# A change to a kernel

A Trainium2 kernel in raw Bass. Each change is traced through the code before it is run; then its result is given, and at the end why.

## The inputs

From the reference program:

~~~python
kernel_name = 'mk_gnn_ffn_d2_gnn_r16_4999b5'
~~~

The reference program's inputs, by name, type and shape:

~~~text
x: float32 [3125, 256]
src: int32 [100000]
dst: int32 [100000]
edge_attr_128: float32 [100000, 128]
L0_gnn_Wn: float32 [256, 256]
L0_gnn_bn: float32 [256]
L0_gnn_We: float32 [256, 128]
L0_gnn_be: float32 [256]
L0_gnn_attn: float32 [1, 1, 256]
L0_ffn_Wr: float32 [256, 8]
L0_ffn_W1s: float32 [256, 1024]
L0_ffn_b1s: float32 [1024]
L0_ffn_W2s: float32 [1024, 256]
L0_ffn_b2s: float32 [256]
L0_ffn_W1p: float32 [8, 256, 1024]
L0_ffn_b1p: float32 [8, 1024]
L0_ffn_W2p: float32 [8, 1024, 256]
L0_ffn_b2p: float32 [8, 256]
L1_gnn_W1: float32 [256, 1024]
L1_gnn_att_src1: float32 [4, 256]
L1_gnn_att_dst1: float32 [4, 256]
L1_gnn_b1: float32 [1024]
L1_gnn_gn_w: float32 [1024]
L1_gnn_gn_b: float32 [1024]
L1_gnn_gn_ms: float32 [1024]
L1_gnn_W2: float32 [1024, 256]
L1_gnn_att_src2: float32 [1, 256]
L1_gnn_att_dst2: float32 [1, 256]
L1_gnn_b2: float32 [256]
L1_ffn_router_w: float32 [8, 256]
L1_ffn_w1: float32 [8, 256, 256]
L1_ffn_b1: float32 [8, 256]
L1_ffn_w2: float32 [8, 256, 256]
L1_ffn_b2: float32 [8, 256]
~~~

## The kernel

This version passes the check below. Parts that the changes do not touch are left out, as marked.

~~~python
from contextlib import ExitStack
import concourse.bass as bass
from concourse import mybir
F32 = mybir.dt.float32
BF16 = mybir.dt.bfloat16
F16 = mybir.dt.float16
I32 = mybir.dt.int32
ALU = mybir.AluOpType
ACT = mybir.ActivationFunctionType
AX_X = mybir.AxisListType.X
P = 128
BIG = 1.0e30
N_NODES = 3125
D = 256
KD = D // P
NT = -(-N_NODES // P)
# ... lines 17 to 20 left out
EW = EC * P
ER = -(-N_EDGES // EW)
# ... lines 23 to 27 left out
DB = 16
# ... lines 29 to 31 left out
def linked(eng, sem, start=0):
# ... lines 33 to 40 left out
        self.nc, self.ctx, self.sems, self.tag = nc, ctx, sems, tag
    def sb(self, name, shape, dt=F32):
        return self.ctx.enter_context(self.nc.sbuf_tensor(f"{self.tag}_{name}", shape, dt))
    def ps(self, name, shape, dt=F32):
        return self.ctx.enter_context(self.nc.psum_tensor(f"{self.tag}_{name}", shape, dt))
    def sem(self, name):
        s = self.nc.alloc_semaphore(f"{self.tag}_{name}")
        self.sems.append(s)
        return s
def at(i, n=1):
    return bass.ds(i, n)
def wait_alone(eng, sem, value):
    eng.wait_ge(sem, value)
    eng.nop(nofuse=True)
# ... lines 55 to 62 left out
        k = Names(nc, ctx, sems, "load")
# ... lines 64 to 84 left out
def project_nodes(nc, sems, tag, X, ident, weights, width, finish, xT_all=None):
# ... lines 86 to 99 left out
        turned_ready, xT_ready = k.sem("turned_ready"), k.sem("xT_ready")
# ... lines 101 to 187 left out
        ends = k.sb("ends", [1, 2])
# ... lines 189 to 195 left out
        step, dst_ready, lo_ready = k.sem("step"), k.sem("dst_ready"), k.sem("lo_ready")
        ready, turned_ready, copied = k.sem("ready"), k.sem("turned_ready"), k.sem("copied")
        below_ready, count_ready, stored = k.sem("below_ready"), k.sem("count_ready"), k.sem("stored")
# ... lines 199 to 293 left out
        bias = k.sb("bias", [P, KD])
# ... lines 295 to 302 left out
            turned_ready, copied = ki.sem("turned_ready"), ki.sem("copied")
# ... lines 304 to 349 left out
AT_ONCE = 16
# ... lines 351 to 378 left out
        sel_step, step = k.sem("sel_step"), k.sem("step")
        score_ready, turned_ready, copied = k.sem("score_ready"), k.sem("turned_ready"), k.sem("copied")
# ... lines 381 to 385 left out
        top = k.sb("top", [ER, EW])
        ends = k.sb("ends", [ER, 2])
# ... lines 388 to 392 left out
        part = [k.sb(f"part{n}", [ER, EW]) for n in range(3)]
# ... lines 394 to 554 left out
RING = 16
def edge_matrices(nc, sems, g, X):
    with ExitStack() as ctx:
# ... lines 558 to 574 left out
        agg_kept, step, new_step = k.sem("agg_kept"), k.sem("step"), k.sem("new_step")
        stored, cleared = k.sem("stored"), k.sem("cleared")
# ... lines 577 to 590 left out
        def _(dve):
            link = linked(dve, step)
            nc.vector.memset(zeros[:, :], 0.0).then_inc(zeroed, 1)
            def hot(b, c, item):
                slot = item % RING
# ... lines 596 to 610 left out
        def _(pool):
            nc.gpsimd.memset(AT[:, :, :], 0.0).then_inc(AT_clear, 1)
            nc.gpsimd.memset(no_rows[:, :], 0.0).then_inc(AT_clear, 1)
            def weigh(b, c, item):
                slot = item % RING
                wait_alone(pool, hot_ready, item + 1)
                nc.gpsimd.tensor_tensor(lane[:, at(slot), 1:4, :].rearrange("p o n l -> p (o n) l"),
                                        lane[:, at(slot), 0, :].to_broadcast([P, 3, P]),
                                        g.PT[:, at(c), :].rearrange("p o (n u) -> p (o n) u", u=1).to_broadcast([P, 3, P]),
                                        ALU.mult).then_inc(weighted_ready, 1)
            all_items(pool, weigh)
        @block.tensor
        def _(pe):
# ... lines 624 to 631 left out
            with pe.Fori(0, NT) as i:
                first = bound(pe, i * SUB)
                for s in range(SUB):
                    cb, wb = cbank[s % 2], wbank[s % 2]
                    def add(b, c, item):
                        slot = item % RING
# ... lines 638 to 661 left out
        def _(act):
# ... lines 663 to 666 left out
            with act.Fori(0, NT) as i:
                act.wait_ge(stored, i * 16 + 16)
                for s in range(SUB):
# ... lines 670 to 673 left out
                    mine = bass.ds(s * DB, DB)
# ... lines 675 to 682 left out
        def _(sp):
# ... lines 684 to 689 left out
            sp.sem_inc(stored, 32)
            with sp.Fori(0, NT) as i:
                sp.wait_ge(counts_ready, i * SUB + SUB)
                sp.wait_ge(stored, i * 16 + 32)
                sp.dma_start(g.ct[at(i), :, :].rearrange("o p w -> (o p) w"),
                             counts[:, at(i % 2), :].rearrange("p o w -> p (o w)")).then_inc(stored, 16)
            sp.wait_ge(stored, 32 + NT * 16)
H1 = 4
SLOPE1 = 0.2
def gnn1_tables(nc, sems, g, X, a):
    with ExitStack() as ctx:
        k = Names(nc, ctx, sems, "tab1")
        wa = k.sb("wa", [P, KD, 2 * H1])
        with ExitStack() as inner:
# ... lines 704 to 708 left out
            loaded, step, turned_ready = ki.sem("loaded"), ki.sem("step"), ki.sem("turned_ready")
            block = inner.enter_context(nc.Block())
            @block.sync
            def _(sp):
                sp.dma_start(g.W1[:, :, :], a["L1_gnn_W1"].rearrange("(k p) n -> p k n", p=P)).then_inc(loaded, 16)
                for n, name in enumerate(("L1_gnn_att_src1", "L1_gnn_att_dst1")):
# ... lines 715 to 718 left out
            def _(dve):
                link = linked(dve, step)
                dve.wait_ge(loaded, 64)
                for n in range(2):
                    for c in range(KD):
                        link(nc.vector.tensor_tensor(prod[:, :, :], att[n][:, :, :],
                                                     g.W1[:, c, :].rearrange("p (h c) -> p h c", h=H1), ALU.mult))
# ... lines 726 to 729 left out
                dve.wait_ge(turned_ready, 1)
                nc.vector.tensor_copy(g.b1c[:, :], turned[:, 0:H1 * KD])
            @block.tensor
            def _(pe):
                pe.wait_ge(loaded, 64)
                nc.tensor.transpose(turned[:, 0:H1 * KD], b1rows[:, :],
                                    g.ident[0:H1 * KD, 0:H1 * KD]).then_inc(turned_ready, 1)
        def finish(i, psum, xn):
            nc.vector.tensor_copy(g.XN[:, at(i), 0:D], xn)
            return nc.vector.tensor_copy(g.AL[:, at(i), :], psum[:, 0:2 * H1])
        project_nodes(nc, sems, "ln1", X, g.ident, lambda c: wa[:, c, :], 2 * H1, finish)
    rows_of(nc, sems, "rows1", g, g.AL, 2 * H1, g.al_rows)
def rows_of(nc, sems, tag, g, table, n, dram):
    with ExitStack() as ctx:
# ... lines 744 to 746 left out
        turned_ready, copied, stored = k.sem("turned_ready"), k.sem("copied"), k.sem("stored")
        block = ctx.enter_context(nc.Block())
        @block.tensor
        def _(pe):
            for j in range(n):
                if j >= 2:
                    pe.wait_ge(copied, j - 1)
                nc.tensor.transpose(turned[j % 2][:, 0:P], table[:, :, j], g.ident[:, :]).then_inc(turned_ready, 1)
        @block.scalar
        def _(act):
            for j in range(n):
                act.wait_ge(turned_ready, j + 1)
                nc.scalar.activation(row[:, j, :], turned[j % 2][:, 0:P], ACT.Copy).then_inc(copied, 1)
        @block.sync
        def _(sp):
            for j in range(n):
# ... lines 763 to 782 stand in the diff
        aggT = [k.sb(f"aggT{b}", [P, D]) for b in range(2)]
        h1t = k.sb("h1t", [P, H1 * KD, P])
        absT = k.ps("absT", [P, 4096], BF16)
# ... lines 786 to 805 stand in the diff
            return flat(t, half).rearrange("p (t d) -> p t d", d=P)
# ... lines 807 to 859 stand in the diff
                act.wait_ge(rd_ready, i * UN + h + 1)
                if not early:
                    act.wait_ge(turned_ready, i * UN + h - 1)
                nc.scalar.activation(aggn[h % 2][:, :], agg[h % 2][:, 0:D], ACT.Copy,
                                     scale=rd[:, h % 2:h % 2 + 1]).then_inc(s_ready, 1)
            def copy_turned(i, h, early):
                act.wait_ge(turned_ready, i * UN + h + 1)
                if not early:
                    act.wait_ge(out_ready, i * UN + h)
                nc.scalar.activation(aggT[h % 2][:, :], fin[:, 0:D], ACT.Copy).then_inc(t_ready, 1)
            def keep_out(i, h, first_tile):
                act.wait_ge(out_ready, i * UN + h + 1)
                if h == 0 and not first_tile:
                    act.wait_ge(stored, i * 16)
                for c in range(KD):
                    j = h * KD + c
# ... lines 876 to 930 stand in the diff
                n = i * UN + h
                pe.wait_ge(A_ready, n * 2 + 1)
                if not early:
                    pe.wait_ge(s_ready, n - 1)
                for t in range(NT):
                    if t == halves[1].start:
                        if middle is not None:
                            middle()
                        pe.wait_ge(A_ready, n * 2 + 2)
                    last = nc.tensor.matmul(agg[h % 2][:, 0:D + 1], A[h % 2][:, t, :], g.XN[:, t, :],
                                            start=(t == 0), stop=(t == NT - 1))
                last.then_inc(head_done, 1)
            def turn_sums(i, h, before=2):
                n = i * UN + h
                pe.wait_ge(s_ready, n + 1)
                if before > 0:
                    pe.wait_ge(t_ready, n)
                if before > 1:
                    pe.wait_ge(o_ready, n - 1)
                for c in range(KD):
                    last = nc.tensor.transpose(fin[:, c * P:(c + 1) * P], aggn[h % 2][:, c * P:(c + 1) * P],
                                               g.ident[:, :])
                last.then_inc(turned_ready, 1)
            def times_w1(i, h, early):
                n = i * UN + h
                pe.wait_ge(t_ready, n + 1)
                if not early:
                    pe.wait_ge(o_ready, n)
                for o in range(KD):
                    for c in range(KD):
                        last = nc.tensor.matmul(fin[:, D + o * P:D + (o + 1) * P],
                                                g.W1[:, c, (h * KD + o) * P:(h * KD + o + 1) * P],
# ... lines 963 to 974 stand in the diff
                        turn_sums(i - 1, H1 - 1)
                    if h >= 2:
# ... lines 977 to 984 stand in the diff
            times_w1(NT - 1, H1 - 1, False)
        @block.vector
# ... lines 987 to 1020 stand in the diff
                    dve.wait_ge(e_ready, n * 2 + part + 1)
                    if not early and part == 0:
# ... lines 1023 to 1029 stand in the diff
                n = i * UN + h
                dve.wait_ge(head_done, n + 1)
# ... lines 1032 to 1062 stand in the diff
H_IN = 4
SQ_PARTS = 4
ACT_J = 5
def normalise_hidden(nc, sems, g, a):
    J = H1 * KD
    with ExitStack() as ctx:
        k = Names(nc, ctx, sems, "norm")
        hT = k.sb("hT", [P, NT, J, P])
# ... lines 1071 to 1082 left out
        scale = k.sb("scale", [P, J])
        bias = k.sb("bias", [P, J])
# ... lines 1085 to 1088 left out
        names = "dve_sq loaded sum_ready turned_ready step shift_ready sq_ready var_ready std_ready scale_ready n_ready p_ready p_taken sq_step"
        (dve_sq, loaded, sum_ready, turned_ready, step, shift_ready, sq_ready, var_ready, std_ready, scale_ready, n_ready,
         p_ready, p_taken, sq_step) = (k.sem(n) for n in names.split())
        block = ctx.enter_context(nc.Block())
        @block.sync
        def _(sp):
            for n, name in enumerate(("L1_gnn_gn_w", "L1_gnn_gn_b", "L1_gnn_gn_ms")):
                sp.dma_start(par_rows[n * J:(n + 1) * J, :], a[name].rearrange("(j p) -> j p", p=P)).then_inc(loaded, 16)
            sp.dma_start(w2[:, :, 0:D], a["L1_gnn_W2"].rearrange("(j p) n -> p j n", p=P)).then_inc(loaded, 16)
            for n, name in enumerate(("L1_gnn_att_src2", "L1_gnn_att_dst2")):
# ... lines 1099 to 1104 left out
        def _(dve):
            link = linked(dve, step)
            dve.wait_ge(loaded, 96)
            for n in range(2):
                link(nc.vector.tensor_tensor(prod[:, :, :], w2[:, :, 0:D],
                                             att[n][:, :].rearrange("p (o c) -> p o c", o=1).to_broadcast([P, J, D]),
                                             ALU.mult))
                link(nc.vector.tensor_reduce(w2[:, :, D + n:D + n + 1], prod[:, :, :], AX_X, ALU.add))
            dve.wait_ge(turned_ready, 1)
# ... lines 1114 to 1124 left out
            nc.vector.tensor_scalar(shift[:, :], shift[:, :], -1.0, None, ALU.mult).then_inc(shift_ready, 1)
            dve.wait_ge(shift_ready, 1)
            n = 0
            for j in range(ACT_J, J):
                for part, (t0, t1, width) in enumerate(((0, 8, P), (8, 16, P), (16, NT - 1, P), (NT - 1, NT, N_LAST))):
                    half = prod[:, :, :].rearrange("p (b j) c -> p b (j c)", b=2)[:, n % 2, :]
                    mine = half[:, 0:(t1 - t0) * width]
# ... lines 1132 to 1136 left out
                    nc.vector.tensor_tensor_reduce(out=mine, in0=mine, in1=mine, scale=1.0, scalar=0.0, op0=ALU.mult,
                                                   op1=ALU.add, accum_out=sq[:, part, j:j + 1]).then_inc(dve_sq, 1)
# ... lines 1139 to 1142 left out
            nc.vector.tensor_scalar(var[:, :], var[:, :], 1.0 / N_NODES, 1e-5, ALU.mult, ALU.add).then_inc(var_ready, 1)
# ... lines 1144 to 1147 left out
            nc.vector.tensor_tensor(bias[:, :], bias[:, :], par[:, 1, :], ALU.add).then_inc(scale_ready, 1)
# ... lines 1149 to 1155 left out
        def _(act):
            act.wait_ge(shift_ready, 1)
            n = 0
            for j in range(ACT_J):
                for part, (t0, t1, width) in enumerate(((0, NT // 2, P), (NT // 2, NT - 1, P), (NT - 1, NT, N_LAST))):
# ... lines 1161 to 1163 left out
                    last = nc.scalar.activation(out, hT[:, t0:t1, j, 0:width], ACT.Square, bias=shift[:, j:j + 1],
                                                accum_out=sq[:, part, j:j + 1])
# ... lines 1166 to 1191 left out
CBUF = 5
def gat_single(nc, sems, g, X, a):
    halves = (slice(0, NT // 2 + 1), slice(NT // 2 + 1, NT))
    with ExitStack() as ctx:
        k = Names(nc, ctx, sems, "gat2")
        als = k.sb("als", [P, NT * P])
        b2row = k.sb("b2row", [P, D])
        C = k.sb("C", [P, CBUF, NT * P])
        ar = k.sb("ar", [P, CBUF, P])
        work = [k.sb(f"work{b}", [P, NT * P]) for b in range(2)]
        A = [k.sb(f"A{b}", [P, NT, P]) for b in range(2)]
        absent = k.sb("absent", [P, NT * P], BF16)
        junk = k.sb("junk", [P, NT * P], BF16)
        mx = k.sb("mx", [P, 1])
        m = k.sb("m", [P, 1])
        m_row = k.sb("m_row", [P, P])
        m_diag = k.sb("m_diag", [P, P])
        rd = k.sb("rd", [P, 2])
        absT = k.ps("absT", [P, 4096], BF16)
# ... lines 1211 to 1218 left out
        def tiles(eng, body):
            for i in range(3):
                body(i, i % 2)
            with strides_from(eng, 3, NT - 4, PAIR) as i:
                for u in range(PAIR):
                    body(i + u, (3 + u) % 2)
            for i in range(NT - 4, NT):
                body(i, i % 2)
        def near_end(i, ahead):
            return isinstance(i, int) and i + ahead >= NT
        def slot(i):
            return at(i % CBUF)
        def flat(t, half):
            return t[:, half.start * P:half.stop * P]
        def by_tile(t, half):
            return flat(t, half).rearrange("p (t d) -> p t d", d=P)
        @block.sync
        def _(sp):
            sp.dma_start(als[:, :], every_lane(g.al_rows[0], NT * P)).then_inc(rows_in, 16)
            sp.dma_start(b2row[:, :], every_lane(a["L1_gnn_b2"], D)).then_inc(rows_in, 16)
            def load(i):
                sp.dma_start(C[:, slot(i), :].rearrange("p o n -> p (o n)"),
                             g.ct[at(i), :, :].rearrange("o p n -> p (o n)")).then_inc(c_in, 16)
                sp.dma_start(ar[:, slot(i), :].rearrange("p o d -> p (o d)"),
                             every_lane(g.al_rows[1, bass.ds(i * P, P)], P)).then_inc(c_in, 16)
            def body(i, b):
                if near_end(i, 4):
                    return
                if not (isinstance(i, int) and i < 1):
                    sp.wait_ge(A_ready, i * 2)
                sp.wait_ge(c_in, i * 32 + 128)
                load(i + 4)
# ... lines 1251 to 1256 left out
        def _(pool):
            def body(i, b):
                if not (isinstance(i, int) and i < 2):
                    wait_alone(pool, A_ready, i * 2 - 2)
                wait_alone(pool, c_in, i * 32 + 32)
                for half in halves:
                    shape = [P, half.stop - half.start, P]
                    nc.gpsimd.tensor_tensor(by_tile(work[b], half), g.AL[:, half, 0:1].to_broadcast(shape),
                                            ar[:, slot(i), :].to_broadcast(shape), ALU.add).then_inc(u_ready, 1)
                wait_alone(pool, mrow_kept, i + 1)
                for part, half in enumerate(halves):
                    wait_alone(pool, v_ready, i * 2 + (part + 1))
                    w3 = by_tile(work[b], half)
                    nc.gpsimd.tensor_tensor(w3, w3, m_row[:, :].rearrange("p (o d) -> p o d", o=1)
                                            .to_broadcast([P, half.stop - half.start, P]),
                                            ALU.subtract).then_inc(w_ready, 1)
            tiles(pool, body)
        @block.scalar
        def _(act):
            def absents(i):
                wait_alone(act, loops_in, i + 1)
                if not (isinstance(i, int) and i == 0):
                    wait_alone(act, absT_ready, i)
                nc.scalar.activation(absent[:, :], C[:, slot(i), :].rearrange("p o n -> p (o n)"), ACT.Relu,
                                     scale=-BIG, bias=g.big[:, 0:1]).then_inc(absent_ready, 1)
            def keep_max(i):
                act.wait_ge(mrow_ready, i + 1)
                nc.scalar.activation(m_row[:, :], mrow[:, 0:P], ACT.Copy).then_inc(mrow_kept, 1)
            def body(i, b):
                for part, half in enumerate(halves):
                    act.wait_ge(w_ready, i * 2 + (part + 1))
                    nc.scalar.activation(flat(work[b], half), flat(work[b], half), ACT.Exp).then_inc(e_ready, 1)
                if not near_end(i, 1):
                    keep_max(i + 1)
                if not near_end(i, 3):
                    absents(i + 3)
# ... lines 1293 to 1299 left out
            def turn_absent(i):
                pe.wait_ge(absent_ready, i + 1)
                if not (isinstance(i, int) and i == 0):
                    pe.wait_ge(tops_ready, i)
                for t in range(NT):
                    last = nc.tensor.transpose(absT[:, t * P:(t + 1) * P], absent[:, t * P:(t + 1) * P],
                                               g.ident16[:, :])
                last.then_inc(absT_ready, 1)
# ... lines 1308 to 1312 left out
            def body(i, b):
                pe.wait_ge(A_ready, i * 2 + 1)
                if not (isinstance(i, int) and i < 2):
                    pe.wait_ge(added, i - 1)
                for t in range(NT):
                    if t == halves[1].start:
                        if not near_end(i, 2):
                            spread_max(i + 2)
                        if not near_end(i, 3):
                            turn_absent(i + 3)
                        pe.wait_ge(A_ready, i * 2 + 2)
                    last = nc.tensor.matmul(agg[b][:, 0:D + 1], A[b][:, t, :], g.XN[:, t, :],
                                            start=(t == 0), stop=(t == NT - 1))
                last.then_inc(head_done, 1)
# ... lines 1327 to 1335 left out
            def self_loops(i):
                dve.wait_ge(c_in, i * 32 + 32)
                mine = C[:, slot(i), bass.ds(i * P, P)].rearrange("p o n -> p (o n)")
                nc.vector.tensor_tensor(mine, mine, g.ident[:, :], ALU.add).then_inc(loops_in, 1)
# ... lines 1340 to 1355 left out
            def leaky(i, b):
                for part, half in enumerate(halves):
                    dve.wait_ge(u_ready, i * 2 + (part + 1))
                    w = flat(work[b], half)
                    nc.vector.scalar_tensor_tensor(out=w, in0=w, scalar=SLOPE1, in1=w, op0=ALU.mult,
                                                   op1=ALU.max).then_inc(v_ready, 1)
            def weigh(i, b):
                for part, half in enumerate(halves):
                    dve.wait_ge(e_ready, i * 2 + (part + 1))
                    if part == 0 and not (isinstance(i, int) and i < 2):
                        dve.wait_ge(head_done, i - 1)
                    nc.vector.scalar_tensor_tensor(out=A[b][:, half, :].rearrange("p t d -> p (t d)"),
                                                   in0=flat(work[b], half), scalar=1.0,
                                                   in1=C[:, slot(i), half.start * P:half.stop * P]
                                                   .rearrange("p o n -> p (o n)"),
                                                   op0=ALU.min, op1=ALU.mult).then_inc(A_ready, 1)
# ... lines 1372 to 1379 left out
            def body(i, b):
                leaky(i, b)
                if not (isinstance(i, int) and i < 2):
                    add_output(i - 2, b)
                if not near_end(i, 3):
                    self_loops(i + 3)
                if not near_end(i, 2):
                    top(i + 2)
                weigh(i, b)
# ... lines 1389 to 1400 left out
E = 8
def moe(nc, sems, tag, g, X, F, router, w1, b1, w2, b2, shared=None, residual=False):
    KF = F // P
    S = 0 if shared is None else 1
# ... lines 1405 to 1412 left out
        m.slot = k.sb("slot", [P, 2, NT], I32)
# ... lines 1414 to 1430 left out
def load_router(nc, sems, tag, g, wr, router, b1c, b1, b2r, b2, shared, KF):
    S = 0 if shared is None else 1
    rows = (E + S) * KF
# ... lines 1434 to 1438 left out
        loaded, turned_ready = k.sem("loaded"), k.sem("turned_ready")
# ... lines 1440 to 1470 left out
    shape = [P, NT, E]
# ... lines 1472 to 1479 left out
        first = [k.sb(f"first{n}", shape) for n in range(2)]
# ... lines 1481 to 1488 left out
        tiles = k.sb("tiles", [P, E])
        ends = k.sb("ends", [P, E])
# ... lines 1491 to 1496 left out
        top = k.sb("top", [P, NT])
# ... lines 1498 to 1500 left out
        bias = [k.ps(f"bias{b}", [P, 512]) for b in range(2)]
        step, rank_ready, shifted, exp_ready = k.sem("step"), k.sem("rank_ready"), k.sem("shifted"), k.sem("exp_ready")
        weight_ready, turned_ready = k.sem("weight_ready"), k.sem("turned_ready")
# ... lines 1504 to 1616 left out
def experts(nc, sems, tag, g, X, m, w1, w2, shared, KF, n_exp):
    S = n_exp - E
    F = KF * P
    nh = min(4, KF)
    before = BEFORE if S else 0
    groups = NT // GROUP
    slot_groups = SLOT_TILES // GROUP
    with ExitStack() as ctx:
# ... lines 1625 to 1633 left out
        scattered, turned_ready, turned_kept = k.sem("scattered"), k.sem("turned_ready"), k.sem("turned_kept")
        rows_in = [k.sem(f"rows_in{b}") for b in range(2)]
        h_ready, gelu_done, h_used, y_kept = k.sem("h_ready"), k.sem("gelu_done"), k.sem("h_used"), k.sem("y_kept")
        expert_done, all_kept, stored = k.sem("expert_done"), k.sem("all_kept"), k.sem("stored")
# ... lines 1638 to 1642 left out
        def routed(eng, body, expert_end=lambda hi: None):
# ... lines 1644 to 1652 left out
        def _(sp):
            def load(b, one, two):
                sp.dma_start(w1b[b][:, :, :], one).then_inc(w_in[b], 16)
                sp.dma_start(w2b[b][:, :, :], two).then_inc(w_in[b], 16)
# ... lines 1657 to 1737 left out
        def _(act):
            act.sem_inc(h_used, KF)
            def activate(item, bias):
                for f in range(KF):
                    wait_alone(act, h_used, item * KF + (f + 1))
                    wait_alone(act, h_ready, item * KF + (f + 1))
                    nc.scalar.activation(h[:, f, :], hbank[f % nh][:, 0:P], ACT.Gelu,
                                         bias=bias(f)).then_inc(gelu_done, 1)
# ... lines 1746 to 1754 left out
        def _(dve):
# ... lines 1756 to 1764 left out
            with strides(dve, SLOT_TILES, 2) as t:
                for u in range(2):
                    dve.wait_ge(turned_ready, t + (u + 1))
# ... lines 1768 to 1775 left out
            def combine(q):
                dve.wait_ge(gathered[q], 2 * GROUP * 16)
                for n in range(2):
                    if q + n > 0:
                        dve.wait_ge(added, (q * 2 + n) * GROUP)
                    for t in range(q * GROUP, (q + 1) * GROUP):
                        nc.vector.scalar_tensor_tensor(out=X[:, t, :], in0=xgT[:, 2 * t + n, :],
                                                       scalar=m.slot_weight[:, n, t:t + 1], in1=X[:, t, :],
                                                       op0=ALU.mult, op1=ALU.add).then_inc(added, 1)
# ... lines 1785 to 1798 left out
def build(nc, a, out):
    sems = []
    with ExitStack() as ctx:
        k = Names(nc, ctx, sems, "kept")
        g = Kept()
        X = k.sb("X", [P, NT, D])
        g.ident = k.sb("ident", [P, P])
        g.ident16 = k.sb("ident16", [P, P], BF16)
        g.iota_p = k.sb("iota_p", [P, 1])
        load_nodes(nc, sems, a["x"], X, g.ident, g.ident16, g.iota_p)
        g.ct = nc.dram_tensor("count_matrix", [NT, P, NT * P], F32, kind=SCRATCH).ap()
        g.dpad = nc.dram_tensor("dst_padded", [E_PAD + 2], F32, kind=SCRATCH).ap()
        g.slot_rows = nc.dram_tensor("slot_rows", [SLOT_TILES * P, D], F32, kind=SCRATCH).ap()
        g.srclo = nc.dram_tensor("src_low_bits", [E_PAD], F16, kind=SCRATCH).ap()
# ... lines 1813 to 1829 left out
            edge_constants(nc, sems, g, a["src"], a["dst"], g.dpad, g.srclo)
            gnn0_project(nc, sems, g, X, a)
            g.PT = e.sb("PT", [P, CH, 3])
            edge_softmax(nc, sems, g, a)
            edge_matrices(nc, sems, g, X)
        moe(nc, sems, "moe0", g, X, 1024, a["L0_ffn_Wr"], a["L0_ffn_W1p"], a["L0_ffn_b1p"], a["L0_ffn_W2p"],
            a["L0_ffn_b2p"], shared=(a["L0_ffn_W1s"], a["L0_ffn_b1s"], a["L0_ffn_W2s"], a["L0_ffn_b2s"]))
        nc.clear_and_free_semaphores(sems)
# ... lines 1838 to 1843 stand in the diff
            g.XN = e.sb("XN", [P, NT, D + 1])
            g.AL = e.sb("AL", [P, NT, 2 * H1])
            g.W1 = e.sb("W1", [P, KD, H1 * D])
            g.b1c = e.sb("b1c", [P, H1 * KD])
# ... lines 1848 to 1854 stand in the diff
            a["L1_ffn_b2"], residual=True)
        store_nodes(nc, sems, X, out)
def store_nodes(nc, sems, X, out):
    with ExitStack() as ctx:
        k = Names(nc, ctx, sems, "store")
        stored = k.sem("stored")
        block = ctx.enter_context(nc.Block())
        @block.sync
        def _(sp):
            full = (NT - 1) * P
            sp.dma_start(out[0:full, :].rearrange("(t p) d -> p t d", p=P), X[:, 0:NT - 1, :]).then_inc(stored, 16)
            sp.dma_start(out[full:N_NODES, :], X[0:N_LAST, NT - 1, :]).then_inc(stored, 16)
            sp.wait_ge(stored, 32)
SCRATCH = "Internal"
_OUT = ((N_NODES, D), "float32")
def kernel(**inputs):
# ... lines 1871 to 1876 left out
    for name, value in inputs.items():
        a = _np.ascontiguousarray(value)
        arrays[f"in_{name}_dram"] = a
        args[name] = nc.dram_tensor(f"in_{name}_dram", a.shape, _mybir.dt.from_np(a.dtype), kind="ExternalInput").ap()
    shape, dtype = _OUT
    out = nc.dram_tensor("out_dram", shape, _mybir.dt.from_np(_np.dtype(dtype)), kind="ExternalOutput").ap()
# ... lines 1883 to 1885 left out
~~~

## The check

Each version is built for the chip and then run in the instruction-level simulator with its race detector on. The run must end, and the outputs must be finite and agree with the reference within bounds. A version can fail by a data race, a semaphore race, a deadlock, NaN or inf, wrong values, a read of memory that it has not written, or a refusal by the build. The simulator fills memory that was never written with NaN and refuses most reads of bytes that still belong to an earlier tile.

## Change 1, to the kernel above

~~~diff
--- before.py
+++ after.py
@@ -763,20 +763,27 @@
                 sp.wait_ge(copied, j + 1)
                 sp.dma_start(dram[j].rearrange("(t p) -> t p", p=P), row[:, j, :]).then_inc(stored, 16)
             sp.wait_ge(stored, n * 16)
-def gat_heads(nc, sems, g):
+def gat_heads(nc, sems, g, X):
     UN = H1
+    CB = 3
     halves = (slice(0, NT // 2 + 1), slice(NT // 2 + 1, NT))
     with ExitStack() as ctx:
         k = Names(nc, ctx, sems, "gat1")
         als = k.sb("als", [P, H1, NT * P])
-        C = k.sb("C", [P, 2, NT * P])
+        s08 = k.sb("s08", [P, NT, H1])
+        s02 = k.sb("s02", [P, NT, H1])
+        C = k.sb("C", [P, CB, NT * P])
         ar = k.sb("ar", [P, 2, H1, P])
-        work = [k.sb(f"work{b}", [P, NT * P]) for b in range(2)]
+        room = X[:, :, :].rearrange("p t d -> p (t d)")
+        work = [room[:, b * NT * P:(b + 1) * NT * P] for b in range(2)]
         A = [k.sb(f"A{b}", [P, NT, P]) for b in range(2)]
         absent = k.sb("absent", [P, NT * P], BF16)
+        junk = k.sb("junk", [P, NT * P], BF16)
         mx = k.sb("mx", [P, H1])
         m = k.sb("m", [P, H1])
         m_row = k.sb("m_row", [P, H1, P])
+        r1 = k.sb("r1", [P, H1, P])
+        r2 = k.sb("r2", [P, H1, P])
         m_diag = k.sb("m_diag", [P, H1, P])
         rd = k.sb("rd", [P, 2])
         aggn = [k.sb(f"aggn{b}", [P, D]) for b in range(2)]
@@ -786,20 +793,28 @@
         agg = [k.ps(f"agg{b}", [P, 512]) for b in range(2)]
         mrow = k.ps("mrow", [P, 512])
         fin = k.ps("fin", [P, 512])
-        names = ("rows_in c_in loops_in absent_ready absT_ready tops_ready mrow_ready mrow_kept u_ready v_ready w_ready "
-                 "e_ready A_ready head_done rd_ready s_ready turned_ready t_ready out_ready o_ready stored step")
-        (rows_in, c_in, loops_in, absent_ready, absT_ready, tops_ready, mrow_ready, mrow_kept, u_ready, v_ready, w_ready,
-         e_ready, A_ready, head_done, rd_ready, s_ready, turned_ready, t_ready, out_ready, o_ready, stored,
-         step) = (k.sem(n) for n in names.split())
+        names = ("rows_in c_in loops_in absent_ready absT_ready top_done m_step tops_ready mrow_ready mrow_kept r_ready "
+                 "u_ready e_ready A_ready head_done rd_ready s_ready turned_ready t_ready out_ready o_ready stored "
+                 "scaled_in scaled_s x_out x_in")
+        (rows_in, c_in, loops_in, absent_ready, absT_ready, top_done, m_step, tops_ready, mrow_ready, mrow_kept, r_ready,
+         u_ready, e_ready, A_ready, head_done, rd_ready, s_ready, turned_ready, t_ready, out_ready, o_ready, stored,
+         scaled_in, scaled_s, x_out, x_in) = (k.sem(n) for n in names.split())
         block = ctx.enter_context(nc.Block())
         def tiles(eng, body):
-            body(0, first=True)
+            body(0)
             body(1)
-            with eng.Fori(2, NT - 1) as i:
+            with eng.Fori(2, NT - 2) as i:
                 body(i)
-            body(NT - 1, last=True)
-        def parity(i):
-            return at(i % 2)
+            body(NT - 2)
+            body(NT - 1)
+        def starts(i, n=1):
+            return isinstance(i, int) and i < n
+        def near_end(i, ahead):
+            return isinstance(i, int) and i + ahead >= NT
+        def slot(i):
+            return at(i % CB)
+        def following(i, h):
+            return (i, h + 1) if h + 1 < H1 else (i + 1, 0)
         def flat(t, half):
             return t[:, half.start * P:half.stop * P]
         def by_tile(t, half):
@@ -807,53 +822,50 @@
         @block.sync
         def _(sp):
             def load(i):
-                sp.dma_start(C[:, parity(i), :].rearrange("p o n -> p (o n)"),
+                sp.dma_start(C[:, slot(i), :].rearrange("p o n -> p (o n)"),
                              g.ct[at(i), :, :].rearrange("o p n -> p (o n)")).then_inc(c_in, 16)
-                sp.dma_start(ar[:, parity(i), :, :].rearrange("p o h d -> p (o h) d"),
+                sp.dma_start(ar[:, at(i % 2), :, :].rearrange("p o h d -> p (o h) d"),
                              g.al_rows[H1:2 * H1, bass.ds(i * P, P)].rearrange("(o h) d -> o h d", o=1)
                              .to_broadcast([P, H1, P])).then_inc(c_in, 16)
-            def body(i, first=False, last=False):
-                if not last:
-                    if not first:
+            def body(i):
+                if not near_end(i, 2):
+                    if not starts(i):
                         sp.wait_ge(A_ready, i * UN * 2)
-                    sp.wait_ge(c_in, i * 32 + 32)
-                    load(i + 1)
-                if not first:
+                    sp.wait_ge(c_in, i * 32 + 64)
+                    load(i + 2)
+                if not starts(i):
                     store(i - 1)
             def store(i):
                 sp.wait_ge(o_ready, i * UN + UN)
                 sp.dma_start(g.h1[at(i), :, :].rearrange("o p n -> p (o n)"),
                              h1t[:, :, :].rearrange("p j d -> p (j d)")).then_inc(stored, 16)
+            sp.dma_start(g.x_rows[:, :], room).then_inc(x_out, 16)
             load(0)
             sp.dma_start(als[:, :, :].rearrange("p h n -> p (h n)"),
                          every_lane(g.al_rows[0:H1, :].rearrange("h n -> (h n)"), H1 * NT * P)).then_inc(rows_in, 16)
+            sp.wait_ge(c_in, 32)
+            load(1)
             tiles(sp, body)
+            sp.wait_ge(A_ready, NT * UN * 2)
+            sp.dma_start(room, g.x_rows[:, :]).then_inc(x_in, 16)
             store(NT - 1)
+            sp.wait_ge(x_in, 16)
             sp.wait_ge(stored, NT * 16)
         @block.gpsimd
         def _(pool):
-            def body(i, first=False, last=False):
-                for h in range(H1):
-                    n = i * UN + h
-                    if not (first and h < 2):
-                        wait_alone(pool, A_ready, n * 2 - 2)
-                    if h == 0:
-                        wait_alone(pool, c_in, i * 32 + 32)
-                    for half in halves:
-                        shape = [P, half.stop - half.start, P]
-                        nc.gpsimd.tensor_tensor(by_tile(work[h % 2], half),
-                                                g.AL[:, half, h:h + 1].to_broadcast(shape),
-                                                ar[:, parity(i), h, :].to_broadcast(shape),
-                                                ALU.add).then_inc(u_ready, 1)
-                    if h == 0:
-                        wait_alone(pool, mrow_kept, i + 1)
-                    for part, half in enumerate(halves):
-                        wait_alone(pool, v_ready, n * 2 + part + 1)
-                        w3 = by_tile(work[h % 2], half)
-                        nc.gpsimd.tensor_tensor(w3, w3, m_row[:, h, :].rearrange("p (o d) -> p o d", o=1)
-                                                .to_broadcast([P, half.stop - half.start, P]),
-                                                ALU.subtract).then_inc(w_ready, 1)
-            tiles(pool, body)
+            def rows(i):
+                mine = ar[:, at(i % 2), :, :].rearrange("p o h d -> p (o h) d")
+                wait_alone(pool, c_in, i * 32 + 32)
+                if not starts(i):
+                    wait_alone(pool, u_ready, i * UN * 2)
+                nc.gpsimd.tensor_scalar(r2[:, :, :], mine, SLOPE1, None, ALU.mult).then_inc(scaled_in, 1)
+                wait_alone(pool, mrow_kept, i + 1)
+                nc.gpsimd.tensor_tensor(r1[:, :, :], mine, m_row[:, :, :], ALU.subtract).then_inc(r_ready, 1)
+                wait_alone(pool, scaled_in, i + 1)
+                nc.gpsimd.tensor_tensor(r2[:, :, :], r2[:, :, :], m_row[:, :, :], ALU.subtract).then_inc(r_ready, 1)
+            rows(0)
+            with pool.Fori(1, NT) as i:
+                rows(i)
         @block.scalar
         def _(act):
             def scale_sums(i, h, early):
@@ -876,55 +888,66 @@
                     last = nc.scalar.activation(h1t[:, j, :], fin[:, D + c * P:D + (c + 1) * P], ACT.Identity,
                                                 bias=g.b1c[:, j:j + 1])
                 last.then_inc(o_ready, 1)
-            def absents(i, first=False):
+            def absents(i):
                 wait_alone(act, loops_in, i + 1)
-                if not first:
-                    wait_alone(act, tops_ready, i)
-                nc.scalar.activation(absent[:, :], C[:, parity(i), :].rearrange("p o n -> p (o n)"), ACT.Relu,
+                if not starts(i):
+                    wait_alone(act, absT_ready, i)
+                nc.scalar.activation(absent[:, :], C[:, slot(i), :].rearrange("p o n -> p (o n)"), ACT.Relu,
                                      scale=-BIG, bias=g.big[:, 0:1]).then_inc(absent_ready, 1)
-            def keep_max(i, first=False):
+            def keep_max(i):
                 act.wait_ge(mrow_ready, i + 1)
-                if not first:
-                    act.wait_ge(w_ready, i * UN * 2)
+                if not starts(i):
+                    act.wait_ge(r_ready, i * 2)
                 nc.scalar.activation(m_row[:, :, :].rearrange("p h d -> p (h d)"), mrow[:, 0:H1 * P],
                                      ACT.Copy).then_inc(mrow_kept, 1)
+            def exps(i, h):
+                for part, half in enumerate(halves):
+                    act.wait_ge(u_ready, (i * UN + h) * 2 + part + 1)
+                    for t in range(half.start, half.stop):
+                        w = work[h % 2][:, t * P:(t + 1) * P]
+                        last = nc.scalar.activation(w, w, ACT.Exp, bias=s02[:, t, h:h + 1])
+                    last.then_inc(e_ready, 1)
             def back(i, h, by):
                 return (i + (h - by) // H1, (h - by) % H1)
-            def ends(i, h, first=False, over=False):
+            def ends(i, h, over=False):
                 for by, do in ((2, scale_sums), (3, copy_turned), (4, keep_out)):
                     ti, th = back(i, h, by)
-                    if (first and h < by) or (over and h - by >= H1):
+                    if (isinstance(ti, int) and ti < 0) or (over and h - by >= H1):
                         continue
                     start = isinstance(ti, int) and ti == 0
                     do(ti, th, start and {scale_sums: th < 2, copy_turned: th < 1, keep_out: True}[do])
-            def body(i, first=False, last=False):
+            def body(i):
                 for h in range(H1):
-                    for part, half in enumerate(halves):
-                        act.wait_ge(w_ready, (i * UN + h) * 2 + part + 1)
-                        nc.scalar.activation(flat(work[h % 2], half), flat(work[h % 2], half),
-                                             ACT.Exp).then_inc(e_ready, 1)
-                    ends(i, h, first)
-                    if h == H1 - 1 and not last:
+                    ni, nh = following(i, h)
+                    if not near_end(ni, 0):
+                        exps(ni, nh)
+                    ends(i, h)
+                    if h == 1 and not near_end(i, 2):
+                        absents(i + 2)
+                    if h == 2 and not near_end(i, 1):
                         keep_max(i + 1)
-                    if h == 0 and not last:
-                        absents(i + 1)
-            absents(0, first=True)
-            keep_max(0, first=True)
+            absents(0)
+            keep_max(0)
+            absents(1)
+            act.wait_ge(scaled_s, 1)
+            exps(0, 0)
             tiles(act, body)
             for h in range(H1, H1 + 4):
                 ends(NT - 1, h, over=True)
         @block.tensor
         def _(pe):
-            def turn_absent(i, first=False):
+            def turn_absent(i):
                 pe.wait_ge(absent_ready, i + 1)
-                if not first:
-                    pe.wait_ge(tops_ready, i)
+                if not starts(i):
+                    pe.wait_ge(top_done, i * H1)
                 for t in range(NT):
                     last = nc.tensor.transpose(absT[:, t * P:(t + 1) * P], absent[:, t * P:(t + 1) * P],
                                                g.ident16[:, :])
                 last.then_inc(absT_ready, 1)
             def spread_max(i):
                 pe.wait_ge(tops_ready, i + 1)
+                if not starts(i):
+                    pe.wait_ge(mrow_kept, i)
                 nc.tensor.matmul(mrow[:, 0:H1 * P], g.ones[:, :], m_diag[:, :, :].rearrange("p h d -> p (h d)"),
                                  start=True, stop=True).then_inc(mrow_ready, 1)
             def head(i, h, early, middle=None):
@@ -963,12 +986,13 @@
                                                 aggT[h % 2][:, c * P:(c + 1) * P],
                                                 start=(c == 0), stop=(c == KD - 1))
                 last.then_inc(out_ready, 1)
-            def body(i, first=False, last=False):
+            def body(i):
+                first = starts(i)
                 for h in range(H1):
-                    if h == H1 - 1 and not last:
+                    head(i, h, first and h < 2,
+                         (lambda: turn_absent(i + 2)) if h == 1 and not near_end(i, 2) else None)
+                    if h == 1 and not near_end(i, 1):
                         spread_max(i + 1)
-                    head(i, h, first and h < 2,
-                         (lambda: turn_absent(i + 1)) if h == 0 and not last else None)
                     if h >= 1:
                         turn_sums(i, h - 1, h - 1 if first else 2)
                     elif not first:
@@ -977,8 +1001,9 @@
                         times_w1(i, h - 2, first and h == 2)
                     elif not first:
                         times_w1(i - 1, H1 + h - 2, False)
-            turn_absent(0, first=True)
+            turn_absent(0)
             spread_max(0)
+            turn_absent(1)
             tiles(pe, body)
             turn_sums(NT - 1, H1 - 1)
             times_w1(NT - 1, H1 - 2, False)
@@ -987,34 +1012,39 @@
         def _(dve):
             def self_loops(i):
                 dve.wait_ge(c_in, i * 32 + 32)
-                mine = C[:, parity(i), bass.ds(i * P, P)].rearrange("p o n -> p (o n)")
+                mine = C[:, slot(i), bass.ds(i * P, P)].rearrange("p o n -> p (o n)")
                 nc.vector.tensor_tensor(mine, mine, g.ident[:, :], ALU.add).then_inc(loops_in, 1)
             def top(i, h):
                 if h == 0:
                     wait_alone(dve, absT_ready, i + 1)
-                else:
-                    wait_alone(dve, step, i * (H1 + 2) + h)
-                nc.vector.tensor_tensor_reduce(out=absent[:, :], in0=als[:, h, :], in1=absT[:, 0:NT * P], scale=1.0,
+                if not (starts(i) and h == 0):
+                    wait_alone(dve, top_done, i * H1 + h)
+                nc.vector.tensor_tensor_reduce(out=junk[:, :], in0=als[:, h, :], in1=absT[:, 0:NT * P], scale=1.0,
                                                scalar=-3.0e38, op0=ALU.subtract, op1=ALU.max,
-                                               accum_out=mx[:, h:h + 1]).then_inc(step, 1)
+                                               accum_out=mx[:, h:h + 1]).then_inc(top_done, 1)
             def tops(i):
-                per = H1 + 2
-                dve.wait_ge(step, i * per + H1)
+                dve.wait_ge(top_done, i * H1 + H1)
                 nc.vector.tensor_tensor(m[:, :], mx[:, :], g.AL[:, at(i), H1:2 * H1].rearrange("p o h -> p (o h)"),
-                                        ALU.add).then_inc(step, 1)
-                dve.wait_ge(step, i * per + H1 + 1)
+                                        ALU.add).then_inc(m_step, 1)
+                dve.wait_ge(m_step, i * 2 + 1)
                 nc.vector.scalar_tensor_tensor(out=m[:, :], in0=m[:, :], scalar=SLOPE1, in1=m[:, :],
-                                               op0=ALU.mult, op1=ALU.max).then_inc(step, 1)
-                dve.wait_ge(step, i * per + H1 + 2)
-                for h in range(H1):
-                    last = nc.vector.tensor_scalar(m_diag[:, h, :], g.ident[:, :], m[:, h:h + 1], None, ALU.mult)
-                last.then_inc(tops_ready, 1)
-            def leaky(i, h):
-                for part, half in enumerate(halves):
-                    dve.wait_ge(u_ready, (i * UN + h) * 2 + part + 1)
-                    w = flat(work[h % 2], half)
-                    nc.vector.scalar_tensor_tensor(out=w, in0=w, scalar=SLOPE1, in1=w, op0=ALU.mult,
-                                                   op1=ALU.max).then_inc(v_ready, 1)
+                                               op0=ALU.mult, op1=ALU.max).then_inc(m_step, 1)
+                dve.wait_ge(m_step, i * 2 + 2)
+                if not starts(i):
+                    dve.wait_ge(mrow_ready, i)
+                nc.vector.tensor_tensor(m_diag[:, :, :],
+                                        g.ident[:, :].rearrange("p (o d) -> p o d", o=1).to_broadcast([P, H1, P]),
+                                        m[:, :].rearrange("p (h o) -> p h o", o=1).to_broadcast([P, H1, P]),
+                                        ALU.mult).then_inc(tops_ready, 1)
+            def lift(i, h):
+                if h == 0:
+                    dve.wait_ge(r_ready, i * 2 + 2)
+                for half in halves:
+                    for t in range(half.start, half.stop):
+                        last = nc.vector.scalar_tensor_tensor(out=work[h % 2][:, t * P:(t + 1) * P], in0=r1[:, h, :],
+                                                              scalar=s08[:, t, h:h + 1], in1=r2[:, h, :],
+                                                              op0=ALU.add, op1=ALU.max)
+                    last.then_inc(u_ready, 1)
             def weigh(i, h, early):
                 n = i * UN + h
                 for part, half in enumerate(halves):
@@ -1023,7 +1053,7 @@
                         dve.wait_ge(head_done, n - 1)
                     nc.vector.scalar_tensor_tensor(out=A[h % 2][:, half, :].rearrange("p t d -> p (t d)"),
                                                    in0=flat(work[h % 2], half), scalar=1.0,
-                                                   in1=C[:, parity(i), half.start * P:half.stop * P]
+                                                   in1=C[:, slot(i), half.start * P:half.stop * P]
                                                    .rearrange("p o n -> p (o n)"),
                                                    op0=ALU.min, op1=ALU.mult).then_inc(A_ready, 1)
             def invert(i, h, early):
@@ -1032,31 +1062,41 @@
                 if not early:
                     dve.wait_ge(s_ready, n - 1)
                 nc.vector.reciprocal(rd[:, h % 2:h % 2 + 1], agg[h % 2][:, D:D + 1]).then_inc(rd_ready, 1)
-            def body(i, first=False, last=False):
+            def body(i):
                 for h in range(H1):
-                    leaky(i, h)
+                    if h == 0 and not near_end(i, 1):
+                        top(i + 1, 1)
+                    if h == 1:
+                        if not near_end(i, 1):
+                            top(i + 1, 2)
+                        if not near_end(i, 2):
+                            self_loops(i + 2)
+                    if h == 2 and not near_end(i, 1):
+                        top(i + 1, 3)
+                        tops(i + 1)
+                    if h == 3 and not near_end(i, 2):
+                        top(i + 2, 0)
+                    ni, nh = following(i, h)
+                    if not near_end(ni, 0):
+                        lift(ni, nh)
                     if h >= 2:
-                        invert(i, h - 2, first)
-                    elif not first:
+                        invert(i, h - 2, starts(i))
+                    elif not starts(i):
                         invert(i - 1, H1 + h - 2, False)
-                    if not last:
-                        if h == 0:
-                            self_loops(i + 1)
-                        elif h == 1:
-                            top(i + 1, 0)
-                        elif h == 2:
-                            top(i + 1, 1)
-                            top(i + 1, 2)
-                        else:
-                            top(i + 1, 3)
-                            tops(i + 1)
-                    weigh(i, h, first and h < 2)
+                    weigh(i, h, starts(i) and h < 2)
+            nc.vector.tensor_scalar(s08[:, :, :], g.AL[:, :, 0:H1], 1.0 - SLOPE1, None, ALU.mult)
+            nc.vector.tensor_scalar(s02[:, :, :], g.AL[:, :, 0:H1], SLOPE1, None, ALU.mult).then_inc(scaled_s, 1)
             self_loops(0)
             dve.wait_ge(loops_in, 1)
             dve.wait_ge(rows_in, 16)
             for h in range(H1):
                 top(0, h)
             tops(0)
+            self_loops(1)
+            top(1, 0)
+            dve.wait_ge(scaled_s, 1)
+            dve.wait_ge(x_out, 16)
+            lift(0, 0)
             tiles(dve, body)
             invert(NT - 1, H1 - 2, False)
             invert(NT - 1, H1 - 1, False)
@@ -1838,6 +1878,7 @@
         sems.clear()
         nc.all_engine_barrier()
         g.al_rows = nc.dram_tensor("score_rows", [2 * H1, NT * P], F32, kind=SCRATCH).ap()
+        g.x_rows = nc.dram_tensor("nodes_aside", [P, NT * D], F32, kind=SCRATCH).ap()
         g.h1 = nc.dram_tensor("hidden", [NT, P, H1 * D], F32, kind=SCRATCH).ap()
         with ExitStack() as layer1:
             e = Names(nc, layer1, sems, "f")
@@ -1848,7 +1889,7 @@
             g.ones = e.sb("ones", [P, P])
             g.big = e.sb("big", [P, 1])
             gnn1_tables(nc, sems, g, X, a)
-            gat_heads(nc, sems, g)
+            gat_heads(nc, sems, g, X)
             normalise_hidden(nc, sems, g, a)
             gat_single(nc, sems, g, X, a)
         moe(nc, sems, "moe1", g, X, 256, a["L1_ffn_router_w"], a["L1_ffn_w1"], a["L1_ffn_b1"], a["L1_ffn_w2"],
~~~

### Trace

1. Hunks, in the diff's order.
- The signature gains X. CB is 3 and C becomes [P,3,3200]; ar keeps two slots. s08, s02, junk, r1 and r2 are new, and work becomes two halves of X.
- The semaphores change: v_ready, w_ready and step go; top_done, m_step, r_ready, scaled_in, scaled_s, x_out and x_in come. The loop is now Fori(2, 23), with bodies 0, 1, 23 and 24 peeled.
- SP saves X to x_rows, prefetches two tiles ahead, and restores X at the end.
- Pool runs only `rows(i)`, making r1 and r2.
- ScalarE does exps per tile with bias s02, one head ahead. absents moves two tiles ahead.
- PE moves turn_absent two tiles ahead and moves spread_max.
- VectorE replaces leaky by lift, writes junk instead of absent, and builds m_diag in one instruction.
- build adds x_rows and passes X.

2. Space and views. NT is ceil(3125/128) = 25, so X holds 25·256 = 6400 floats per partition, and two work halves need 2·3200 = 6400. They fit exactly. Additions: C 12800 bytes, junk 6400, r1 and r2 4096, s08 and s02 800, in all 24096. The old work freed 25600. The sum shrinks.

3. Algebra. Is the score still max(z, 0.2z) − m, with z = s + r? lift gives max(0.8s + (r − m), 0.2r − m), and the Exp bias adds 0.2s. That yields max(s + r, 0.2(s + r)) − m. The values agree. Each `s02[:, t, h:h + 1]` is a [P,1] bias, as ScalarE takes it.

4. Use of X as scratch. Can lift overwrite X before it is saved? VectorE holds `dve.wait_ge(x_out, 16)` before lift(0,0), and ScalarE touches work only after u_ready. At the end SP holds `sp.wait_ge(A_ready, NT * UN * 2)` = 200, which is every weigh, before loading room back, and then waits x_in 16. The read of x_rows follows its write through x_out, lift and A_ready. These accesses are ordered.

5. C slots. Body i loads tile i+2 into slot (i+2)%3 = (i−1)%3, which held tile i−1. For i ≥ 1 `sp.wait_ge(A_ready, i * UN * 2)` covers the eight increments of each earlier tile. For i = 0, slot 2 is fresh. C is safe.

6. ar slots. The same load writes `ar[:, at(i % 2), :, :]` inside load, so load(i+2) reuses the slot of tile i itself. Who reads ar(i), and does SP wait for that reader? The reader is Pool's rows(i): a tensor_scalar after c_in i*32+32, then a subtract after `wait_alone(pool, mrow_kept, i + 1)`.

7. Middle trip, i = 5. SP waits for A_ready 40, the end of weigh(4,3). On VectorE, body(4) at h = 3 runs lift(5,0) before weigh(4,3), and lift(5,0) holds `dve.wait_ge(r_ready, i * 2 + 2)` = 12. Both ar reads of rows(5) precede r_ready 12: the subtract is the instruction that brings it to 11, and the tensor_scalar completes through scaled_in before the last r2 subtract. Load(7) is therefore ordered after them. The last load is tile 24 in body 22, with A_ready 176, and it is covered the same way.

8. First trip, i = 0. `if not starts(i):` skips the A_ready wait, because starts(0) is true. SP's whole list before load(2) is: x_out DMA, load(0), als DMA, `sp.wait_ge(c_in, 32)`, load(1), `sp.wait_ge(c_in, i * 32 + 64)` = 64. Load(2) then writes ar slot 2%2 = 0, which holds ar(0). None of these waits comes from Pool, ScalarE, PE or VectorE; c_in counts only DMA completions.

9. Does something indirect order rows(0) before load(2)? rows(0) starts at c_in 32, but its subtract needs mrow_kept 1. That needs keep_max(0), spread_max(0), tops(0) and four tensor_tensor_reduce passes of 3200 columns, which start only after rows_in. SP needs none of that chain to reach load(2). By size, each pass takes at least 3200/0.96 ns, about 3.3 µs, so about 13 µs after als lands. Load(1) and load(2) bring about 1.6 MB each, roughly 4 µs apiece at the rates the Trainium skill gives in its DMA page. The write may well land before the subtract reads. The read of ar slot 0 by Pool and the DMA write into it have no order.

10. Could this be saved by the old arrangement? In the removed code body 0 issued load(1) into slot 1, so the missing first-trip wait was harmless. C went to three slots; ar did not. The suspicion of step 6 stands for i = 0 only.

11. Remaining buffers. absents(i) overwrites absent after absT_ready i, so the transposes have read it, and the reduce now writes junk. turn_absent waits `top_done, i * H1`, all readers of absT. m_diag waits mrow_ready i, and m_row is rewritten after r_ready 2i. r2 is rewritten after u_ready 8i, all eight lift marks per tile. r1 is rewritten after mrow_kept, on the same Pool queue behind that wait. These close.

12. Deadlock, tile 0. PE head(0,1) holds turn_absent(2), needing absent_ready 3 and top_done 8. absents(2) needs loops_in 3, given at VectorE h = 1; top(1,3) comes at h = 2, where of PE invert(0,0) and weigh(0,2) need only head_done 1. spread_max(1) follows tops(1); keep_max(1) and rows(1) then raise r_ready to 4 for lift(1,0) at h = 3. No cycle appears.

13. Semaphore counts. load(1) follows c_in 32 and load(2) follows c_in 64, so each level has only its own pair of DMAs. No semaphore race is seen.

14. Weighing. The build has no visible ground for refusal and the waits make progress. The fault met first is the unordered DMA write of ar(2) over ar(0) against Pool's reads in rows(0), present on every schedule because no wait joins the two. Wrong values could follow from the same overlap, but the race detector should report it first. The forecast is a data race.

Verdict before the run: it fails with a data race (chance of passing: 4 in 100).

### Result

The version failed with a data race.

~~~text
RaceCondition: Single-core race (core 0)
WRITE(gat1_ar) without proper synchronization with prior op READ(gat1_ar) which is Pool instruction #1317, but this WRITE is only synchronized with Pool instructions through #1316. The current op is SDMA packets on HWDGE queue of SP (qSPDynamicHW) engines 0,1,2,3,4,5,6,7,8,9,10,11,12,13,14,15 (#207 on engine 0).
Prior Instruction I-6409 :  PL TensorScalarPtr out=[dt.float32@gat1_r2_set:[[512, 128], [1, 512]]] in=[dt.float32@gat1_ar_set:[[1024, 128], [1, 512]], 0.2] op0=AluOpType.mult reverse0=False op1=AluOpType.bypass reverse1=False apply_transpose=False is_tensor_scalar_addr=False is_scalar_tensor_tensor=False is_tensor_tensor_scan=False negate_second_output=False  update:S[gat1_scaled_in]++1
Current Instruction I-6329 :  SP DMACopy out=[dt.float32@gat1_ar_set:[[1024, 128], [128, 4], [1, 128]]] in=[dt.float32@score_rows_set+13056:[[0, 128], [3200, 4], [1, 128]]] queue=qSPDynamicHW mode=Copy oob_is_err=True cce_op=AluOpType.bypass single_packet=False ant_dge_precooked=True  update:S[gat1_c_in]+=16
~~~

## Trying a fix

Step 8 found this fault: the message's SP DMACopy into `gat1_ar` is load(2), and Pool #1317, the `TensorScalarPtr` by 0.2, is the slot 0 reader in rows(0). SP needs r_ready 2 before load(2); a third ar slot would cost 2048 bytes in a nearly full SBUF.

~~~diff
--- before.py
+++ after.py
@@ -832,4 +832,6 @@
                     if not starts(i):
                         sp.wait_ge(A_ready, i * UN * 2)
+                    if starts(i):
+                        sp.wait_ge(r_ready, 2)
                     sp.wait_ge(c_in, i * 32 + 64)
                     load(i + 2)
~~~

r_ready 2 counts both subtracts of rows(0), and the second waits for scaled_in, so every read of ar(0) precedes load(2). Later trips stay covered by A_ready through lift. The chain to r_ready 2 needs only tile 0 and als, both issued earlier, so no deadlock appears; the third r_ready increment follows u_ready 8. No space is added. The remaining risk is a second fault that the early race hid. Chance of passing: 85 in 100.

The patched version failed with a data race.

~~~text
RaceCondition: Single-core race (core 0)
WRITE(kept_X) without proper synchronization with prior op READ(kept_X) which is DVE instruction #3012, but this WRITE is only synchronized with DVE instructions through #2986.
Prior Instruction I-8360 : DVE TensorScalarPtr wait:S[gat1_e_ready]>=1 out=[dt.float32@gat1_A0_set:[[3200, 128], [1, 1664]]] in=[dt.float32@kept_X_set:[[6400, 128], [1, 1664]], 1, dt.float32@gat1_C_set:[[9600, 128], [1, 1664]]] op0=AluOpType.min reverse0=False op1=AluOpType.mult reverse1=False apply_transpose=False is_tensor_scalar_addr=False is_scalar_tensor_tensor=True is_tensor_tensor_scan=False negate_second_output=False  update:S[gat1_A_ready]++1
[cut]
~~~

### A second try, on top of the first

The first race is gone; another that it hid now shows. DVE #3012 is part 0 of weigh(0,0), which reads work[0] in X. The 25 instructions of lift(0,1) precede it, so #2986 is top(1,1), the last one that top(1,2) waits for with `top_done`. The current op is cut from the message; the likely one is lift(0,2), the next write to work[0]. Change 1 moved this write from Pool, which held `wait_alone(pool, A_ready, n * 2 - 2)`, to VectorE and dropped that wait. Queue order does not show that the earlier read completed. lift needs the same A_ready count from head 2 on. One wait at its start covers both parts and the later Exp writes, which follow u_ready. No such unguarded reuse appears at the other changed places.

~~~diff
--- before.py
+++ after.py
@@ -1040,4 +1040,6 @@
                                         ALU.mult).then_inc(tops_ready, 1)
             def lift(i, h):
+                if not (starts(i) and h < 2):
+                    dve.wait_ge(A_ready, (i * UN + h) * 2 - 2)
                 if h == 0:
                     dve.wait_ge(r_ready, i * 2 + 2)
~~~

For head n the count 2n - 2 is exactly what weigh up to head n - 2 raises, and that weigh stands before lift of head n in the same queue, so the wait cannot deadlock. The next A_ready increments come after the wait. Heads 0 and 1 write fresh halves behind x_out. No space is added. A further race hidden behind this one, or a limit on build or values, is what remains at risk. Chance of passing: 84 in 100.

The patched version passed the check.

The run confirms both causes: each patch removed the race it named. It proves neither count the smallest; no chip ran the patched version. Both waits cure. The first also holds back C's free slot 2 until `rows(0)` ends. The first try's "nearly full SBUF" rests partly on left-out lines. "the slot 0 reader" overlooks the r1 subtract, another reader. The second could wait part by part; that was not run.

## Why change 1 failed

A write into a reused slot must be ordered after every engine's read of what the slot held, by a wait, a chain of waits or an explicit drain, and this holds for the first trip too when its write lands in a slot already filled. The code and the runs give the rule. Before the change, body 0 also skipped A_ready but loaded tile 1 into the other slot of `ar`.

The Trainium skill's overview says that engines synchronise only through semaphores, so a chip could be harmed: the subtract of `m_row` from `mine` could see tile 2's scores.

The second fault needs the same rule within one engine: the check asks for a completed read before VectorE writes the same bytes again, and queue order does not count. Before the change, Pool's A_ready wait protected the two halves of `work`. The Trainium skill's VectorE page reports stale reads on trn2 when a read follows a write unguarded. Here a write follows a read, so that measurement does not show harm on a chip.

The trace in hindsight. The right cause was reached for the first race. Step 8 decided it, and steps 6 and 7 gave the two-slot reuse and limited it to the first trip. Recounted: A_ready 40 and r_ready 12 at i = 5, A_ready 176 at i = 22, 200 at the end, 24096 added bytes.

The trace missed the second race. Step 4 followed X through its save and restore, and step 11 closed absent, absT, m_diag, m_row, r2 and r1, but neither asked what orders `lift` after the `weigh` two heads earlier. Replacing Pool's add and `leaky` by `lift` moved the first write of `work` from Pool to VectorE, and the A_ready wait went with the Pool code.

Step 9's 1.6 MB counts the copy into C alone; with ar each load writes about 1.9 MB. Its microseconds are an estimate that the verdict did not need. The patched version passed, which agrees with steps 3 and 12 on the algebra and on progress.

To carry over. When a prefetch is made one tile deeper, count the slots of every buffer the load fills, and run the first trip, where the reuse wait is skipped, against each buffer's readers. When a write moves to another engine, carry its reuse wait along or show that another wait or an explicit drain gives the same order, even if the last reader is on that same engine.
